# Random-feature linear attention, then windowed attention and gated feed-forward layers

A Trainium2 kernel in raw Bass, and a series of changes to it. Each change is traced through the code, then its result is given.

Phase A computes random-feature attention one batch entry at a time, with each engine running the same `steps` sequence and working on the next, current and previous entry through the `ahead`, `now` and `behind` flags. For each of the L layers, `t_steps` then runs windowed attention in four units per entry, and `in_loop` runs the gated feed-forward part; `phase` separates the phases by `phase_end`. The tensor engine fills eight PSUM banks. The scalar engine does the exponentials, Gelu and many PSUM copies, the vector engine does statistics, maxima and divisions, and GpSimd raises variances and square sums to the power -0.5. Counting semaphores in `A`, `T` and `G` order the hand-overs inside the phases, and buffers with a parity index hold two entries at once.

## The inputs

The reference program's inputs, by name, type and shape:

~~~text
L0_attn_x: float32 [32, 256, 128]
L0_attn_w_qkv: float32 [384, 128]
L0_attn_w_out: float32 [128, 128]
L0_attn_b_out: float32 [128]
L0_attn_random_features: float32 [64, 8]
L0_ffn_wqkv: float32 [2, 128, 1536]
L0_ffn_q_scale: float32 [2, 64]
L0_ffn_k_scale: float32 [2, 64]
L0_ffn_wo: float32 [2, 512, 128]
L0_ffn_ln_g: float32 [2, 128]
L0_ffn_ln_b: float32 [2, 128]
L0_ffn_w1: float32 [2, 128, 682]
L0_ffn_b1: float32 [2, 682]
L0_ffn_w2: float32 [2, 341, 128]
L0_ffn_b2: float32 [2, 128]
~~~

## The kernel

This version passes the check below. Parts that the changes do not touch are left out, as marked.

~~~python
from contextlib import ExitStack
import numpy as np
import concourse.bass as bass
from concourse import mybir
F32 = mybir.dt.float32
BF16 = mybir.dt.bfloat16
ALU = mybir.AluOpType
ACT = mybir.ActivationFunctionType
AX = mybir.AxisListType
P = 128
TPB = 2
ROWS = 257
HEADS_A, DIM_A, FEAT = 16, 8, 64
GH = 8
HEADS, DH, WIN = 8, 64, 64
UH = 4
EPS_LN, EPS_A = 1e-5, 1e-6
MASKED = -2.0 ** 100
def rotary_tables(tokens):
    half = np.arange(0, DH, 2, dtype=np.float32)
    inv = (1.0 / np.power(np.float32(10000.0), half / np.float32(DH))).astype(np.float32)
    t = np.arange(tokens, dtype=np.float32)
# ... lines 23 to 32 left out
def window_masks():
    i = np.arange(WIN)[:, None]
    j = np.arange(WIN)[None, :]
    own = np.where(i < j, MASKED, 0.0)
    before = np.where(i > j, MASKED, 0.0)
    odd = np.concatenate([before, own], 1)
    even = np.concatenate([own, before], 1)
    first = np.concatenate([own, np.full((WIN, WIN), MASKED)], 1)
    both = [np.concatenate([first, odd], 0), np.concatenate([even, odd], 0)]
    return np.ascontiguousarray(np.stack([np.tile(m, (1, UH)) for m in both], 1).astype(np.float32).reshape(P, -1))
def norm_rows():
    neg = np.zeros((72, GH * FEAT), np.float32)
    ones = np.zeros((64, GH), np.float32)
    for h in range(GH):
        neg[64 + h, h * FEAT:(h + 1) * FEAT] = -1.0
        ones[h * DIM_A:(h + 1) * DIM_A, h] = 1.0
    return neg, ones
def build(nc, x, w_qkv, w_out, b_out, rf, wqkv, q_scale, k_scale, wo, ln_g, ln_b, w1, b1, w2, b2, out,
          upto=5):
    B, N, D = x.shape
    assert N == TPB * P and D == P
    L, _, QKV = wqkv.shape
    INNER = QKV // 3
    HID = w2.shape[1]
    HC = (HID + P - 1) // P
    HW = [min(P, HID - c * P) for c in range(HC)]
# ... lines 59 to 64 left out
    ones_c = nc.inline_tensor(ones_np, name="head_ones")
    with ExitStack() as ctx:
        def sb(name, shape, dt=F32):
            return ctx.enter_context(nc.sbuf_tensor(name, shape, dt))
        def sem(name):
            return ctx.enter_context(nc.semaphore(name))
        x1_d = nc.dram_tensor("x1_d", [B, N, D], F32, kind="Internal").ap()
        y_d = [nc.dram_tensor(f"y{n}_d", [B, ROWS, D], F32, kind="Internal").ap() for n in range(2 * L)]
        ident = sb("ident", [P, P])
        ident_b = sb("ident_b", [P, P], BF16)
        zrow = sb("zrow", [B, D])
        half_neg = sb("half_neg", [P, 16])
        tabs = sb("tabs", [P, 4, TPB, DH])
        masks_f = sb("masks_f", [P, TPB, UH * P])
        masks = sb("masks", [P, TPB, UH * P], BF16)
        rfa = sb("rfa", [72, GH * FEAT])
        rfb = sb("rfb", [72, GH * FEAT])
        rfn = sb("rfn", [72, GH * FEAT])
        hones = sb("hones", [64, GH])
        wq_raw = sb("wq_raw", [P, 4, P])
        wT = sb("wT", [P, 4, P])
        bout = sb("bout", [P, D])
        wqkv_s = sb("wqkv_s", [P, L, QKV])
        wo_s = sb("wo_s", [P, L, INNER // P, D])
        w1_s = sb("w1_s", [P, L, 2 * HID])
# ... lines 90 to 95 left out
        pairs = [ctx.enter_context(nc.psum_tensor(f"banks{2 * n}", [P, 1024], F32)) for n in range(4)]
# ... lines 97 to 103 left out
        set_done = sem("set_done")
        set_c = sem("set_c")
        passed = sem("passed")
        n_w = [0]
        def load(eng, dst, src):
            eng.dma_start(dst, src).then_inc(w_in, 16)
            n_w[0] += 16
        block = ctx.enter_context(nc.Block())
        def setup_sync(sp):
# ... lines 113 to 117 left out
            load(sp, wq_raw[:, 3, :], w_out)
            load(sp, rfn[:, :], neg_c.ap() if hasattr(neg_c, "ap") else neg_c)
            load(sp, hones[:, :], ones_c.ap() if hasattr(ones_c, "ap") else ones_c)
            load(sp, bout[:, :], b_out.rearrange("(a d) -> a d", a=1).broadcast_to([P, D]))
            load(sp, tabs[:].rearrange("p a t d -> p (a t d)"), tabs_c.ap() if hasattr(tabs_c, "ap") else tabs_c)
            load(sp, masks_f[:].rearrange("p t d -> p (t d)"), mask_c.ap() if hasattr(mask_c, "ap") else mask_c)
            load(sp, wqkv_s[:], wqkv.rearrange("l p n -> p l n"))
            load(sp, w1_s[:], w1.rearrange("l p n -> p l n"))
# ... lines 126 to 136 left out
                load(sp, b2_s[:, l, :], b2[l:l + 1, :].broadcast_to([P, D]))
                for s, src in enumerate((q_scale, k_scale)):
                    load(sp, scales[:, 2 * l + s, 0, :], src[l:l + 1, :].broadcast_to([P, DH]))
                    load(sp, scales[:, 2 * l + s, 1, 0:DH // 2], src[l:l + 1, DH // 2:DH].broadcast_to([P, DH // 2]))
                    load(sp, scales[:, 2 * l + s, 1, DH // 2:DH], src[l:l + 1, 0:DH // 2].broadcast_to([P, DH // 2]))
            for n in range(2 * L):
                sp.dma_start(y_d[n][:, 0, :], zrow[:, :]).then_inc(zero_out, 16)
        def setup_gpsimd(pool):
            nc.gpsimd.memset(ident[:], 0.0).then_inc(set_c, 1)
            pool.wait_ge(set_c, 1)
            nc.gpsimd.affine_select(out=ident[:], in_=ident[:], compare_op=ALU.not_equal, fill=1.0, base=0,
                                    pattern=[[-1, P]], channel_multiplier=1).then_inc(set_c, 1)
            nc.gpsimd.memset(half_neg[:], -0.5).then_inc(set_c, 1)
        def setup_vector(dve):
            nc.vector.memset(zrow[:], 0.0)
            nc.vector.memset(rfb[:], 0.0).then_inc(set_id, 1)
            dve.wait_ge(set_c, 2)
            nc.vector.tensor_copy(ident_b[:], ident[:]).then_inc(set_done, 1)
            dve.wait_ge(w_in, n_w[0])
            nc.vector.scalar_tensor_tensor(out=rfa[:], in0=rfb[:], scalar=FEAT ** -0.5, in1=rfn[:],
                                           op0=ALU.mult, op1=ALU.add)
            nc.vector.tensor_copy(masks[:], masks_f[:])
            for l in range(L):
                for a in range(4):
                    s = scales[:, 2 * l + a // 2, a % 2, :].unsqueeze(1).broadcast_to([P, TPB, DH])
                    nc.vector.tensor_tensor(ltab[:, l, a], tabs[:, a], s, ALU.mult).then_inc(set_done, 1)
            for c in range(4):
                dve.wait_ge(set_ps, c + 1)
                nc.vector.tensor_copy(wT[:, c, :], bank[c][:, 0:P]).then_inc(set_done, 1)
            nc.vector.memset(kvb[:], 0.0).then_inc(set_done, 1)
            nc.vector.memset(vaug[:], 1.0).then_inc(set_done, 1)
            nc.vector.memset(vt[:], 1.0).then_inc(set_done, 1)
            nc.vector.memset(ve[:], 1.0).then_inc(set_done, 1)
        N_SET = 1 + 4 * L + 4 + 4
        def setup_tensor(pe):
            pe.wait_ge(set_c, 2)
            pe.wait_ge(w_in, n_w[0])
            for c in range(4):
                nc.tensor.transpose(bank[c][:, 0:P], wq_raw[:, c, :], ident[:]).then_inc(set_ps, 1)
        def setup_done(eng):
            eng.wait_ge(set_done, N_SET)
            eng.wait_ge(set_c, 3)
            eng.wait_ge(w_in, n_w[0])
        kvb = sb("kvb", [P, GH, 18])
        vaug = sb("vaug", [P, 2, TPB, HEADS_A, 9])
        only_a = ctx.enter_context(ExitStack())
        def sa(name, shape, dt=F32):
            return only_a.enter_context(nc.sbuf_tensor(name, shape, dt))
        xa = sa("xa", [P, 2, TPB, D])
        a_st = sa("a_st", [P, TPB, 6])
        a_mv = sa("a_mv", [P, TPB, 2])
        a_ve = sa("a_ve", [P, TPB])
        a_rs = sa("a_rs", [P, TPB])
        a_xn = sa("a_xn", [P, TPB, D])
        a_xT = sa("a_xT", [P, N])
        aug = sa("aug", [72, 2, 4, N])
        a_sq = sa("a_sq", [64, 4, N])
        kf = sa("kf", [P, TPB, 2, GH * FEAT])
        qf = sa("qf", [P, GH, N])
        a_rd = sa("a_rd", [P, TPB, HEADS_A])
        a_o = sa("a_o", [P, TPB, D])
        a_oT = sa("a_oT", [P, N])
        a_y = sa("a_y", [P, TPB, D])
        xr = sa("xr", [P, 2, TPB, D])
        a_y2 = sa("a_y2", [P, TPB, D])
        a_rr = sa("a_rr", [P, TPB * HEADS_A])
        a_st2, a_st3 = (sa(f"a_st{k}", [P, TPB, 6]) for k in (2, 3))
        a_mv2, a_mv3 = (sa(f"a_mv{k}", [P, TPB, 2]) for k in (2, 3))
        a_ve2, a_ve3, a_rs2, a_rs3 = (sa(k, [P, TPB]) for k in ("a_ve2", "a_ve3", "a_rs2", "a_rs3"))
        a_x1 = sa("a_x1", [P, 2, TPB, D])
        a_yo = sa("a_yo", [P, 2, TPB, D])
        A = {k: sem("A_" + k) for k in (
            "x_in0", "x_in1", "st", "mv", "ve", "rs", "xn", "xT_ps", "xT", "qk_ps", "v_ps", "sq", "v", "ss_ps",
            "ss", "nrm", "kf_ps", "kf", "qf_ps", "qf", "kv_ps", "kv", "o_ps", "rd", "o", "oT_ps", "oT", "w_ps",
            "y", "xr_in0", "xr_in1", "rs_xn", "mv2", "mv3", "st2", "ve2", "rs2", "yn", "x1", "st3", "ve3", "rs3", "yo", "out0", "out1")}
        only_a.close()
        FT = 2 * TPB
# ... lines 214 to 259 left out
        T = {k: sem("T_" + k) for k in (
# ... lines 261 to 263 left out
        G = {k: sem("F_" + k) for k in (
            "in0", "in1", "st", "mv", "ve", "rs", "xn", "hT_ps", "hT", "g_ps", "a_ps", "g", "u", "yb", "w_ps", "yn",
            "st2", "mv2", "ve2", "rs2", "ln", "o", "out0", "out1")}
        def until(eng, s, v):
            if isinstance(v, int) and v <= 0:
                return
            eng.wait_ge(s, v)
        def apart(eng):
            eng.sem_inc(passed, 1)
        def inv_std(pool, ve, rs, mv, stats_ready, v, ve_sem, rs_sem):
            until(pool, stats_ready, v)
            apart(pool)
            nc.gpsimd.tensor_scalar(ve, mv, EPS_LN, None, ALU.add).then_inc(ve_sem, 1)
            pool.wait_ge(ve_sem, v)
            nc.gpsimd.tensor_tensor(rs, ve, half_neg[:, 0:ve.shape[-1]], ALU.pow).then_inc(rs_sem, 1)
        def stats(dve, src, st, mv, tiles, st_sem, v, mv_sem):
            for t in range(tiles):
                nc.vector.bn_stats(st[:, t, :], src[:, t, :]).then_inc(st_sem, 1)
            dve.wait_ge(st_sem, v)
            apart(dve)
            for t in range(tiles):
                i = nc.vector.bn_aggr(mv[:, t, :], st[:, t, :])
            i.then_inc(mv_sem, 1)
        def normal(dst, src, mv, rs, t):
            return nc.vector.tensor_scalar(dst[:, t, :], src[:, t, :], mv[:, t, 0:1], rs[:, t:t + 1],
                                           ALU.subtract, ALU.mult)
        def steps(eng, step):
            step(-1, True, False, False)
            step(0, True, True, False)
            step(1, True, True, True)
            step(2, True, True, True)
            with eng.Fori(3, B - 2, 2) as i:
                step(i, True, True, True)
                step(i + 1, True, True, True, odd=False)
            step(B - 1, False, True, True)
            step(B, False, False, True)
        def par_of(i, odd):
            return i % 2 if isinstance(i, int) else int(odd)
        def a_sync(sp, i, ahead, now, behind, odd=True):
            p = par_of(i, odd)
            if ahead:
                until(sp, A["xn"], i)
                sp.dma_start(xa[:, 1 - p], x[bass.ds(i + 1, 1)].rearrange("b (t p) d -> p (b t) d", p=P)
# ... lines 307 to 310 left out
                sp.dma_start(xr[:, 1 - p], x[bass.ds(n, 1)].rearrange("b (t p) d -> p (b t) d", p=P)
                             ).then_inc(A[f"xr_in{1 - p}"], 16)
                sp.wait_ge(A["x1"], n + 1)
                sp.dma_start(x1_d[bass.ds(n, 1)].rearrange("b (t p) d -> p (b t) d", p=P), a_x1[:, 1 - p]
                             ).then_inc(A[f"out{1 - p}"], 16)
                sp.wait_ge(A["yo"], n + 1)
                sp.dma_start(y_d[0][bass.ds(n, 1), 1:ROWS, :].rearrange("b (t p) d -> p (b t) d", p=P), a_yo[:, 1 - p]
                             ).then_inc(A[f"out{1 - p}"], 16)
        def a_pool(pool, i, ahead, now, behind, odd=True):
            p = par_of(i, odd)
            if ahead:
                inv_std(pool, a_ve[:], a_rs[:], a_mv[:, :, 1], A["mv"], i + 2, A["ve"], A["rs"])
            if behind:
                n = i - 1
                inv_std(pool, a_ve2[:], a_rs2[:], a_mv2[:, :, 1], A["mv2"], n + 1, A["ve2"], A["rs2"])
                pool.wait_ge(A["yn"], n + 1)
                pool.wait_ge(A[f"xr_in{1 - p}"], 16 * half_count(n))
                until(pool, A[f"out{1 - p}"], 32 * (half_count(n) - 1))
                nc.gpsimd.tensor_tensor(a_x1[:, 1 - p], a_y2[:], xr[:, 1 - p], ALU.add).then_inc(A["x1"], 1)
                inv_std(pool, a_ve3[:], a_rs3[:], a_mv3[:, :, 1], A["mv3"], n + 1, A["ve3"], A["rs3"])
        def a_act(act, i, ahead, now, behind, odd=True):
            p = par_of(i, odd)
            if behind:
                n = i - 1
                until(act, A["kv_ps"], n)
# ... lines 336 to 342 left out
            if behind:
                until(act, A["o_ps"], n)
                act.wait_ge(A["qf_ps"], 2 * n + 1)
                nc.scalar.activation(qf[:, 0:4].rearrange("p j n -> p (j n)"), psA[0], ACT.Exp).then_inc(A["qf"], 1)
            if now:
                for c in range(2):
# ... lines 349 to 351 left out
                    if c == 0:
                        until(act, A["qf_ps"], 2 * (i - 1))
                    nc.scalar.copy(aug[0:64, p, 2 * c:2 * c + 2, :].rearrange("p g n -> p (g n)"),
                                   bank[4 + c][0:64, :]).then_inc(A["sq"], 1)
            if behind:
                act.wait_ge(A["qf_ps"], 2 * n + 2)
                nc.scalar.activation(qf[:, 4:8].rearrange("p j n -> p (j n)"), psA[1], ACT.Exp).then_inc(A["qf"], 1)
            if now:
                act.wait_ge(A["v_ps"], i + 1)
                until(act, A["kv_ps"], i - 1)
                nc.scalar.copy(vaug[:, p, :, :, 0:DIM_A].rearrange("p t h d -> p (t h) d"),
                               bank[6][:, N:2 * N].rearrange("p (h d) -> p h d", d=DIM_A)).then_inc(A["v"], 1)
            if behind:
                act.wait_ge(A["oT_ps"], n + 1)
                nc.scalar.copy(a_oT[:], bank[6][:, 0:N]).then_inc(A["oT"], 1)
            if now:
                for c in range(2):
                    act.wait_ge(A["ss_ps"], 2 * i + c + 1)
                    nc.scalar.activation(aug[64:72, p, 2 * c:2 * c + 2, :].rearrange("p g n -> p (g n)"),
                                         bank[4 + c][64:72, :], ACT.Sqrt).then_inc(A["nrm"], 1)
        def a_pe(pe, i, ahead, now, behind, odd=True):
            p = par_of(i, odd)
            n = i - 1
            if behind:
                pe.wait_ge(A["nrm"], 2 * (n + 1))
                for t in range(TPB):
                    until(pe, A["qf"], 2 * n - 1 + t)
                    for g in range(2):
                        m = nc.tensor.matmul(bank[2 * t + g][:], aug[:, 1 - p, 2 + g, t * P:(t + 1) * P], rfa[:],
                                             start=True, stop=True)
                    m.then_inc(A["kf_ps"], 1)
            if now:
                pe.wait_ge(A["rs_xn"], i + 1)
                until(pe, A["y"], i - 1)
                until(pe, A["v"], i)
                for t in range(TPB):
                    m = nc.tensor.transpose(bank[6][:, t * P:(t + 1) * P], a_xn[:, t, :], ident[:])
                m.then_inc(A["xT_ps"], 1)
            if behind:
                for g in range(2):
                    pe.wait_ge(A["kf"], 2 * n + 1 + g)
                    for j in range(4):
                        m = nc.tensor.matmul(bank[2 * g + j // 2][:, (j % 2) * N:(j % 2 + 1) * N],
                                             rfa[:, j * P:(j + 1) * P], aug[:, 1 - p, g, :], start=True, stop=True)
                    m.then_inc(A["qf_ps"], 1)
                    if g == 0 and now:
                        pe.wait_ge(A["xT"], i + 1)
                        until(pe, A["nrm"], 2 * i)
                        a_qk(pe)
            if now:
                if not behind:
                    pe.wait_ge(A["xT"], i + 1)
                    until(pe, A["nrm"], 2 * i)
                    a_qk(pe)
                for t in range(TPB):
                    m = nc.tensor.matmul(bank[6][:, N + t * P:N + (t + 1) * P], a_xT[:, t * P:(t + 1) * P],
                                         wT[:, 2, :], start=True, stop=True)
                m.then_inc(A["v_ps"], 1)
            if behind:
                pe.wait_ge(A["kf"], 2 * n + 2)
                pe.wait_ge(A["v"], n + 1)
                until(pe, A["o"], n)
                for j in range(GH):
                    for t in range(TPB):
                        m = nc.tensor.matmul(bank[7][:, 18 * j:18 * j + 18],
# ... lines 417 to 420 left out
            if now:
                pe.wait_ge(A["sq"], 2 * i + 2)
                apart(pe)
                for c in range(2):
                    nc.tensor.matmul(bank[4 + c][64:72, :], hones[:], a_sq[:, 2 * c:2 * c + 2, :].rearrange(
                        "p g n -> p (g n)"), start=True, stop=True).then_inc(A["ss_ps"], 1)
            if behind:
                pe.wait_ge(A["kv"], n + 1)
# ... lines 429 to 434 left out
                pe.wait_ge(A["o"], n + 1)
                pe.wait_ge(A["v"], i + 1 if now else i)
                for t in range(TPB):
                    m = nc.tensor.transpose(bank[6][:, t * P:(t + 1) * P], a_o[:, t, :], ident[:])
# ... lines 439 to 444 left out
        def a_qk(pe):
            for c in range(2):
                for g in range(2):
                    m = nc.tensor.matmul(bank[4 + c][0:64, g * N:(g + 1) * N], wT[:, c, 64 * g:64 * g + 64], a_xT[:],
                                         start=True, stop=True)
                m.then_inc(A["qk_ps"], 1)
        def a_dve(dve, i, ahead, now, behind, odd=True):
            p = par_of(i, odd)
            n = i - 1
            if ahead:
                dve.wait_ge(A[f"x_in{1 - p}"], 16 * half_count(i + 1))
                until(dve, A["rs"], i + 1)
                stats(dve, xa[:, 1 - p], a_st, a_mv, TPB, A["st"], 2 * (i + 2), A["mv"])
            if behind:
                dve.wait_ge(A["kv_ps"], n + 1)
                until(dve, A["o_ps"], n)
                for r in range(2):
                    j = nc.vector.tensor_copy(
                        kvb[64 * r:64 * r + 64, :, 9 * r:9 * r + 9],
                        bank[7][64 * r:64 * r + 64, 0:144].rearrange("p (j c) -> p j c", c=18)[:, :, 9 * r:9 * r + 9])
                j.then_inc(A["kv"], 1)
            if ahead:
                dve.wait_ge(A["rs"], i + 2)
                until(dve, A["xT_ps"], i + 1)
                for t in range(TPB):
                    j = normal(a_xn, xa[:, 1 - p], a_mv, a_rs, t)
                    if t == TPB - 1:
                        j.then_inc(A["rs_xn"], 1)
                dve.wait_ge(A["rs_xn"], i + 2)
                dve.sem_inc(A["xn"], 1)
            if behind:
                o = bank[7][:, 160:448].rearrange("p (h c) -> p h c", c=9)
                rd = a_rd[:].rearrange("p t h -> p (t h)")
                dve.wait_ge(A["o_ps"], n + 1)
# ... lines 479 to 483 left out
                nc.vector.tensor_tensor(a_o[:].rearrange("p t (h d) -> p (t h) d", d=DIM_A), o[:, :, 0:8],
                                        a_rr[:].unsqueeze(2).broadcast_to([P, 2 * HEADS_A, DIM_A]), ALU.mult
                                        ).then_inc(A["o"], 1)
                dve.wait_ge(A["w_ps"], n + 1)
# ... lines 488 to 497 left out
                stats(dve, a_x1[:, 1 - p], a_st3, a_mv3, TPB, A["st3"], 2 * (n + 1), A["mv3"])
                dve.wait_ge(A["rs3"], n + 1)
                until(dve, A[f"out{1 - p}"], 32 * (half_count(n) - 1))
                for t in range(TPB):
                    j = normal(a_yo[:, 1 - p], a_x1[:, 1 - p], a_mv3, a_rs3, t)
                j.then_inc(A["yo"], 1)
        def half_count(n):
            return n // 2 + 1
        MASK_FIRST = True
# ... lines 507 to 521 left out
        def t_store(sp, l, i, odd=True):
            b = i - 1
            n = l * B + b
            sp.wait_ge(T["yn"], 2 * (n + 1))
            sp.dma_start(y_d[2 * l + 1][bass.ds(b, 1), 1:ROWS, :].rearrange("b (t p) d -> p (b t) d", p=P), yn[:]
                         ).then_inc(T["out"], 16)
        def t_pool(pool, l, i, now, behind, odd=True):
            p = par_of(i, odd)
            if now:
                n = l * B + i
                for t in range(TPB):
                    pool.wait_ge(T["ss"], 2 * n + t + 1)
                    apart(pool)
                    nc.gpsimd.tensor_scalar(ss[:, p, t, :], ss[:, p, t, :], 1e-24, None, ALU.max
                                            ).then_inc(T["ssm"], 1)
                    pool.wait_ge(T["ssm"], 2 * n + t + 1)
                    until(pool, T["p"], 4 * (n - 1))
                    nc.gpsimd.tensor_tensor(rr[:, p, t, :], ss[:, p, t, :], half_neg[:], ALU.pow
                                            ).then_inc(T["rr"], 1)
                    pool.wait_ge(T["q"], 2 * n + t + 1)
                    rotary(nc.gpsimd, pool, qraw[:, t, :], m1q, m2q, qrot[:, t, :], l, 0, t, T["qm"],
                           2 * (2 * n + t + 1), T["qT_ps"], 2 * (n - 1) + t + 1 if not isinstance(n, int) or n else 0,
                           T["qrot"])
        def rotary(on, eng, src, m1, m2, dst, l, a, t, m_sem, m_count, read_sem, read_count, done):
            s3 = src.rearrange("p (h d) -> p h d", d=DH)
            s4 = src.rearrange("p (h c d) -> p h c d", c=2, d=DH // 2)
            d4 = m2[:].rearrange("p (h c d) -> p h c d", c=2, d=DH // 2)
            cos = ltab[:, l, a, t, :].unsqueeze(1).broadcast_to([P, HEADS, DH])
            on.tensor_tensor(m1[:].rearrange("p (h d) -> p h d", d=DH), s3, cos, ALU.mult)
            for c in range(2):
                sin = ltab[:, l, a + 1, t, 32 * c:32 * c + 32].unsqueeze(1).broadcast_to([P, HEADS, DH // 2])
                on.tensor_tensor(d4[:, :, c, :], s4[:, :, 1 - c, :], sin, ALU.mult).then_inc(m_sem, 1)
            eng.wait_ge(m_sem, m_count)
            until(eng, read_sem, read_count)
            on.tensor_tensor(dst, m1[:], m2[:], ALU.add).then_inc(done, 1)
        def t_act(act, l, i, now, behind, odd=True):
            p = par_of(i, odd)
            n1 = l * B + i
            n = n1 - 1
            def exps(u):
                act.wait_ge(T["nb"], 4 * n + u + 1)
                until(act, T["pT_ps"], 4 * n + u - 1)
                for j in range(UH):
                    h = 2 * j + u % 2
                    e = nc.scalar.activation(pr[:, u % 2, j, :], bank[u % 2][:, j * P:(j + 1) * P], ACT.Exp,
                                             bias=nb[:, u % 2, j:j + 1], scale=rr[:, 1 - p, u // 2, h:h + 1])
                e.then_inc(T["p"], 1)
            def qk_in(t):
                act.wait_ge(T["q_ps"], 2 * n1 + t + 1)
                until(act, T["qrot"], 2 * (n1 - 1) + t + 1 if not isinstance(n1, int) or n1 else 0)
                nc.scalar.copy(qraw[:, t, :], bank[6 + t][:])
                until(act, T["ss"], 2 * n1 + t)
                nc.scalar.activation(sq[:, 0:INNER], bank[6 + t][:], ACT.Square).then_inc(T["q"], 1)
                act.wait_ge(T["k_ps"], 2 * n1 + t + 1)
                until(act, T["kn"], 2 * (n1 - 1) + t + 1 if not isinstance(n1, int) or n1 else 0)
                nc.scalar.copy(kraw[:, t, :], bank[7 - t][:])
                nc.scalar.activation(sq[:, INNER:], bank[7 - t][:], ACT.Square).then_inc(T["k"], 1)
            def v_in(t):
                act.wait_ge(T["v_ps"], 2 * n1 + t + 1)
                until(act, T["o_ps"], 4 * (n1 - 1))
                v = bank[6 + t][:].rearrange("p (h d) -> p h d", d=DH)
                nc.scalar.copy(vt[:, p, t, :, 0:DH], v)
                r = 64 * (1 - t)
                nc.scalar.copy(ve[r:r + 64, p, :, 0:DH], v[r:r + 64]).then_inc(T["v"], 1)
# ... lines 586 to 619 left out
                act.wait_ge(T["oT_ps"], 2 * n + 2)
                nc.scalar.copy(oT[:, 1].rearrange("p j n -> p (j n)"), bank[2][:]).then_inc(T["oT"], 1)
        def t_dve(dve, l, i, now, behind, odd=True):
            p = par_of(i, odd)
            n1 = l * B + i
            n = n1 - 1
            def peak(u):
                dve.wait_ge(T["s_ps"], 4 * n + u + 1)
                nc.vector.tensor_reduce(mx[:, u % 2, :], bank[u % 2][:].rearrange("p (j k) -> p j k", k=P), AX.X,
                                        ALU.max).then_inc(T["mx"], 1)
                dve.wait_ge(T["mx"], 4 * n + u + 1)
                until(dve, T["p"], 4 * n + u - 1)
                nc.vector.scalar_tensor_tensor(out=nb[:, u % 2, :], in0=mx[:, u % 2, :], scalar=-1.0,
                                               in1=rr[:, 1 - p, u // 2, u % 2:HEADS:2], op0=ALU.mult, op1=ALU.mult
                                               ).then_inc(T["nb"], 1)
            def turned(u):
                dve.wait_ge(T["pT_ps"], 4 * n + u + 1)
                until(dve, T["o_ps"], 4 * n + u - 1)
                nc.vector.tensor_copy(pT[:, 0].rearrange("p j n -> p (j n)"), bank[2][:]).then_inc(T["pTa"], 1)
            def divide(u):
                o = bank[4 + u % 2][:, 0:UH * (DH + 1)].rearrange("p (j d) -> p j d", d=DH + 1)
                dve.wait_ge(T["o_ps"], 4 * n + u + 1)
                nc.vector.reciprocal(rl[:, u % 2, :], o[:, :, DH]).then_inc(T["rl"], 1)
                dve.wait_ge(T["rl"], 4 * n + u + 1)
                until(dve, T["oT_ps"], 2 * (n - 1) + u // 2 + 1)
                nc.vector.tensor_tensor(ot[:, u // 2].rearrange("p (j c d) -> p j c d", c=2, d=DH)[:, :, u % 2, :],
                                        o[:, :, 0:DH], rl[:, u % 2, :].unsqueeze(2).broadcast_to([P, UH, DH]),
                                        ALU.mult).then_inc(T["o"], 1)
            def squares(t):
                dve.wait_ge(T["k"], 2 * n1 + t + 1)
                nc.vector.tensor_reduce(ss[:, p, t, :], sq[:].rearrange("p (h d) -> p h d", d=DH), AX.X, ALU.add
                                        ).then_inc(T["ss"], 1)
            def keys(t):
                dve.wait_ge(T["rr"], 2 * n1 + t + 1)
                until(dve, T["krot"], 2 * n1 + t)
                nc.vector.tensor_tensor(kn[:].rearrange("p (h d) -> p h d", d=DH),
                                        kraw[:, t, :].rearrange("p (h d) -> p h d", d=DH),
                                        rr[:, p, t, HEADS:].unsqueeze(2).broadcast_to([P, HEADS, DH]), ALU.mult
                                        ).then_inc(T["kn"], 1)
                dve.wait_ge(T["kn"], 2 * n1 + t + 1)
                rotary(nc.vector, dve, kn[:], m1k, m2k, krot[:, t, :], l, 2, t, T["km"], 2 * (2 * n1 + t + 1),
                       T["kT_ps"], 2 * (n1 - 1) + t + 1 if not isinstance(n1, int) or n1 else 0, T["krot"])
            def residual(t):
                if t == 0:
                    dve.wait_ge(T[f"y_in{1 - p}"], 16 * half_count(n))
                    until(dve, T["out"], 16 * n)
                dve.wait_ge(T["w_ps"], 2 * n + t + 1)
                nc.vector.tensor_tensor(yn[:, t, :], yt[:, 1 - p, t, :], bank[3][:, 0:D], ALU.add
                                        ).then_inc(T["yn"], 1)
# ... lines 669 to 697 left out
        def t_pe(pe, l, i, now, behind, odd=True):
# ... lines 699 to 701 left out
            def turn(src, t, b, into):
                for j in range(4):
                    m = nc.tensor.transpose(bank[b][:, j * P:(j + 1) * P], src[:, t, j * P:(j + 1) * P], ident[:])
                m.then_inc(into, 1)
# ... lines 706 to 719 left out
            def scores(u):
# ... lines 721 to 724 left out
                nc.tensor.matmul(b[:], ident_b[:], masks[:, t, :], start=True, stop=False, skip_group_check=True)
                for j in range(UH):
                    r, c = 64 * (u % 2), j
                    own = kT[r:r + 64, c, 1 - t, :]
                    for w in range(2):
# ... lines 730 to 733 left out
                        elif t == 0:
                            nc.tensor.matmul(o[:, 0:64], q, own[:, 0:64], start=False, stop=True,
                                             skip_group_check=True)
                        else:
                            both = kT[r:r + 64, c, :, :].rearrange("p t (w k) -> p (t w) k", k=64)[:, 0:4:3, :]
                            nc.tensor.matmul(o, q, both, start=False, stop=True, skip_group_check=True)
                m.then_inc(T["s_ps"], 1)
            def turn_p(u):
                pe.wait_ge(T["p"], 4 * n + u + 1)
                b = (2, 3, 2, 2)[u]
                if u == 0:
                    pe.wait_ge(T["hT"], 2 * n1 + 1 if now else 2 * n1)
                elif u == 1:
                    pe.wait_ge(T["hT"], 2 * n1 + 2 if now else 2 * n1)
                elif u == 2:
                    pe.wait_ge(T["pTa"], 2 * n + 1)
                else:
                    pe.wait_ge(T["pTa"], 2 * n + 2)
                for j in range(UH):
                    m = nc.tensor.transpose(bank[b][:, j * P:(j + 1) * P], pr[:, u % 2, j, :], ident[:])
                m.then_inc(T["pT_ps"], 1)
            def weigh(u):
                t, b = u // 2, bank[4 + u % 2]
                pe.wait_ge(T["pTb" if u % 2 else "pTa"], 2 * n + u // 2 + 1)
                pe.wait_ge(T["v"], 2 * n + 2)
                until(pe, T["o"], 4 * n + u - 1)
                apart(pe)
                for j in range(UH):
                    h = 2 * j + u % 2
                    o = b[:, j * (DH + 1):(j + 1) * (DH + 1)]
                    if t == 0:
                        nc.tensor.matmul(o[0:64], pT[0:64, u % 2, j, 0:64], vt[0:64, 1 - p, 0, h, :],
                                         start=True, stop=True)
                    else:
                        nc.tensor.matmul(o[0:64], pT[:, u % 2, j, 0:64], ve[:, 1 - p, h, :], start=True, stop=True)
                    m = nc.tensor.matmul(o[64:128], pT[:, u % 2, j, 64:128], vt[:, 1 - p, t, h, :],
                                         start=True, stop=True)
                m.then_inc(T["o_ps"], 1)
            def turn_o(t):
                pe.wait_ge(T["o"], 4 * n + 2 * t + 2)
                if t == 0:
                    pe.wait_ge(T["pTb"], 2 * n + 1)
                else:
                    pe.wait_ge(T["pTb"], 2 * n + 2)
                turn(ot, t, 3 - t, T["oT_ps"])
            def out_project(t):
                pe.wait_ge(T["oT"], 2 * n + t + 1)
                if t == 1:
                    pe.wait_ge(T["yn"], 2 * n + 1)
                for c in range(4):
                    m = nc.tensor.matmul(bank[3][:, 0:D], oT[:, t, c, :], wo_s[:, l, c, :],
                                         start=(c == 0), stop=(c == 3))
                m.then_inc(T["w_ps"], 1)
            if behind:
                for t in range(TPB):
                    pe.wait_ge(T["qrot"], 2 * n + t + 1)
                    if t == 0:
                        until(pe, T["oT"], 2 * n)
                    else:
                        pe.wait_ge(T["qT"], 2 * n + 1)
                    turn(qrot, t, 2, T["qT_ps"])
# ... lines 795 to 831 left out
        def t_steps(eng, step):
            step(0, True, False)
            step(1, True, True)
            step(2, True, True)
            with eng.Fori(3, B - 2, 2) as i:
                step(i, True, True)
                step(i + 1, True, True, odd=False)
            step(B - 1, True, True)
            step(B, False, True)
        M = B // 2
# ... lines 842 to 860 left out
        def f_in_count(l, i):
            return 96 * (M // 2 * l) + (96 if l < L - 1 else 128) * half_count(i)
# ... lines 863 to 875 left out
        def f_pool(pool, l, i, odd=False):
            p = par_of(i, odd)
            m = l * M + i
            inv_std(pool, f_ve[:], f_rs[:], f_mv[:, :, 1], G["mv"], m + 1, G["ve"], G["rs"])
            until(pool, G["yn"], m - 1)
            nc.gpsimd.tensor_tensor(f_yb[:, p], f_y[:, p], b2_s[:, l, :].unsqueeze(1).broadcast_to([P, FT, D]),
                                    ALU.add).then_inc(G["yb"], 1)
        def f_pool_end(pool, l, i, odd=False):
            if l == L - 1:
                p = par_of(i, odd)
                inv_std(pool, f_ve2[:], f_rs2[:], f_mv2[:, :, 1], G["mv2"], i + 1, G["ve2"], G["rs2"])
                pool.wait_ge(G["ln"], i + 1)
                until(pool, G[f"out{p}"], 32 * (M // 2 * l) + 32 * (half_count(i) - 1))
                nc.gpsimd.tensor_tensor(f_o[:, p], f_ln[:], f_x1[:, p], ALU.add).then_inc(G["o"], 1)
        def f_act(act, l, i, odd=False):
            m = l * M + i
            for c in range(HC):
                w = HW[c]
                act.wait_ge(G["g_ps"], HC * m + c + 1)
                until(act, G["u"], HC * m + c - 1)
                nc.scalar.activation(f_g[0:w, c % 2, :], bank[2 + c % 2][0:w, :], ACT.Gelu,
                                     bias=b1_s[0:w, l, 1, c:c + 1]).then_inc(G["g"], 1)
        def f_dve_in(dve, l, i, odd=False):
            p = par_of(i, odd)
            m = l * M + i
            dve.wait_ge(G[f"in{p}"], f_in_count(l, i))
            until(dve, G["rs"], m)
            stats(dve, f_h[:, p], f_st, f_mv, FT, G["st"], FT * (m + 1), G["mv"])
            dve.wait_ge(G["rs"], m + 1)
            until(dve, G["hT_ps"], m)
            for t in range(FT):
                j = normal(f_xn, f_h[:, p], f_mv, f_rs, t)
            j.then_inc(G["xn"], 1)
        def f_dve_turned(dve, l, i, odd=False):
            p = par_of(i, odd)
            m = l * M + i
            dve.wait_ge(G["hT_ps"], m + 1)
            until(dve, G["a_ps"], HC * (m - 1))
            nc.vector.tensor_scalar(f_hT[:, p, :], bank[0][:], lngb[:, l, 0:1], lngb[:, l, 1:2], ALU.mult, ALU.add
                                    ).then_inc(G["hT"], 1)
        def f_dve_gate(dve, l, i, odd=False):
            p = par_of(i, odd)
            m = l * M + i
            until(dve, G["w_ps"], m - 1)
            for c in range(HC):
                w = HW[c]
                dve.wait_ge(G["g"], HC * m + c + 1)
                dve.wait_ge(G["a_ps"], HC * m + c + 1)
                nc.vector.scalar_tensor_tensor(out=f_u[0:w, p, c, :], in0=bank[4 + c % 2][0:w, :],
                                               scalar=b1_s[0:w, l, 0, c:c + 1], in1=f_g[0:w, c % 2, :],
                                               op0=ALU.add, op1=ALU.mult).then_inc(G["u"], 1)
        def f_dve_out(dve, l, i, odd=False):
            p = par_of(i, odd)
# ... lines 929 to 946 left out
        def f_pe_turn(pe, l, i, odd=False):
            m = l * M + i
            pe.wait_ge(G["xn"], m + 1)
            until(pe, G["hT"], m)
            for t in range(FT):
                j = nc.tensor.transpose(bank[0][:, t * P:(t + 1) * P], f_xn[:, t, :], ident[:])
            j.then_inc(G["hT_ps"], 1)
# ... lines 954 to 966 left out
        def f_pe_down(pe, l, i, odd=False):
            p = par_of(i, odd)
            m = l * M + i
            pe.wait_ge(G["u"], HC * (m + 1))
            until(pe, G["yn"], m - 1)
            for t in range(FT):
                for c in range(HC):
                    j = nc.tensor.matmul(bank[6 + p][:, t * P:(t + 1) * P], f_u[0:HW[c], p, c, t * P:(t + 1) * P],
                                         w2_s[0:HW[c], l, c, :], start=(c == 0), stop=(c == HC - 1))
            j.then_inc(G["w_ps"], 1)
        def in_loop(eng, first, body, last):
            first()
            body(1, True)
            body(2, False)
            with eng.Fori(3, M - 2, 2) as i:
                body(i, True)
                body(i + 1, False)
            last()
        def phase(eng, k):
            eng.wait_ge(phase_end, k)
# ... lines 987 to 996 left out
                def t_step(i, now, behind, odd=True):
                    t_sync(sp, l, i, now, behind, odd)
                    if behind:
                        t_store(sp, l, i, odd)
# ... lines 1001 to 1004 left out
                def both(i, odd=False):
                    f_sync(sp, l, i + 1, not odd)
                    f_store(sp, l, i, odd)
# ... lines 1008 to 1021 left out
                def both(i, odd=False):
                    f_pool(pool, l, i + 1, not odd)
                    f_pool_end(pool, l, i, odd)
# ... lines 1025 to 1027 left out
        def _(act):
            setup_done(act)
            steps(act, lambda *a, **k: a_act(act, *a, **k))
            for l in range(L):
                phase(act, 2 * l + 1)
                t_steps(act, lambda *a, **k: t_act(act, l, *a, **k))
                phase(act, 2 * l + 2)
                in_loop(act, lambda: f_act(act, l, 0), lambda i, odd: f_act(act, l, i, odd),
                        lambda: f_act(act, l, M - 1))
        @block.vector
        def _(dve):
# ... lines 1039 to 1041 left out
            for l in range(L):
                phase(dve, 2 * l + 1)
                t_steps(dve, lambda *a, **k: t_dve(dve, l, *a, **k))
                phase(dve, 2 * l + 2)
                def both(i, odd=False, ahead=True):
                    if ahead:
                        f_dve_in(dve, l, i + 1, not odd)
                    f_dve_gate(dve, l, i, odd)
                    if ahead:
                        f_dve_turned(dve, l, i + 1, not odd)
                    f_dve_out(dve, l, i, odd)
# ... lines 1053 to 1055 left out
        def _(pe):
# ... lines 1057 to 1059 left out
            for l in range(L):
                phase(pe, 2 * l + 1)
                t_steps(pe, lambda *a, **k: t_pe(pe, l, *a, **k))
                phase(pe, 2 * l + 2)
                def both(i, odd=False, ahead=True):
                    f_pe_up(pe, l, i, odd)
                    if ahead:
                        f_pe_turn(pe, l, i + 1, not odd)
                    f_pe_down(pe, l, i, odd)
                in_loop(pe, lambda: (f_pe_turn(pe, l, 0), both(0)), both, lambda: both(M - 1, True, ahead=False))
_INS = ["L0_attn_x", "L0_attn_w_qkv", "L0_attn_w_out", "L0_attn_b_out", "L0_attn_random_features", "L0_ffn_wqkv",
        "L0_ffn_q_scale", "L0_ffn_k_scale", "L0_ffn_wo", "L0_ffn_ln_g", "L0_ffn_ln_b", "L0_ffn_w1", "L0_ffn_b1",
        "L0_ffn_w2", "L0_ffn_b2"]
def kernel(**inputs):
# ... lines 1074 to 1079 left out
    for name in _INS:
        a = _np.ascontiguousarray(inputs[name])
        arrays[f"in_{name}"] = a
        args.append(nc.dram_tensor(f"in_{name}", a.shape, _mybir.dt.from_np(a.dtype), kind="ExternalInput").ap())
    shape = inputs["L0_attn_x"].shape
    args.append(nc.dram_tensor("out_0", shape, _mybir.dt.float32, kind="ExternalOutput").ap())
# ... lines 1086 to 1089 left out
~~~

## The check

Each version is built for the chip and then run in the instruction-level simulator with its race detector on. The run must end, and the outputs must be finite and agree with the reference within bounds. A version can fail by a data race (a PSUM bank conflict among them), a semaphore race, a deadlock, NaN or inf, wrong values, a read of memory that it has not written, or a refusal by the build. The simulator fills memory that was never written with NaN and refuses most reads of bytes that still belong to an earlier tile.

## Change 1, to the kernel above

~~~diff
--- before.py
+++ after.py
@@ -629,8 +629,9 @@
                                         ALU.max).then_inc(T["mx"], 1)
                 dve.wait_ge(T["mx"], 4 * n + u + 1)
                 until(dve, T["p"], 4 * n + u - 1)
+                h = UH * (u % 2)
                 nc.vector.scalar_tensor_tensor(out=nb[:, u % 2, :], in0=mx[:, u % 2, :], scalar=-1.0,
-                                               in1=rr[:, 1 - p, u // 2, u % 2:HEADS:2], op0=ALU.mult, op1=ALU.mult
+                                               in1=rr[:, 1 - p, u // 2, h:h + UH], op0=ALU.mult, op1=ALU.mult
                                                ).then_inc(T["nb"], 1)
             def turned(u):
                 dve.wait_ge(T["pT_ps"], 4 * n + u + 1)
@@ -642,7 +643,8 @@
                 nc.vector.reciprocal(rl[:, u % 2, :], o[:, :, DH]).then_inc(T["rl"], 1)
                 dve.wait_ge(T["rl"], 4 * n + u + 1)
                 until(dve, T["oT_ps"], 2 * (n - 1) + u // 2 + 1)
-                nc.vector.tensor_tensor(ot[:, u // 2].rearrange("p (j c d) -> p j c d", c=2, d=DH)[:, :, u % 2, :],
+                c = UH * DH * (u % 2)
+                nc.vector.tensor_tensor(ot[:, u // 2, c:c + UH * DH].rearrange("p (j d) -> p j d", d=DH),
                                         o[:, :, 0:DH], rl[:, u % 2, :].unsqueeze(2).broadcast_to([P, UH, DH]),
                                         ALU.mult).then_inc(T["o"], 1)
             def squares(t):
~~~

The change makes `peak` read four adjacent head columns of `rr` for `nb` instead of every second one, and makes `divide` write its four heads to adjacent column blocks of `ot`. Two things are to be checked: whether the `nb` so formed is a valid bias for the exponentials in `exps`, and whether the head order in `ot` matches the rows of `wo_s` that `out_project` multiplies.

`peak` forms `nb` as -1 times `mx` times an `rr` column, one value per partition and block `j`. For odd `u` the columns are now 4 to 7, while `exps` still scales by `h = 2 * j + u % 2`. `nb` is added to all 128 scores of a row and block, so it multiplies every exponential there by one factor. `divide` takes its divisor from `o[:, :, DH]`, the column of `vt` and `ve` that their memset left at 1.0, so the row sum carries the same factor. As an offset `nb` cancels.

`weigh` puts head `2 * j + u % 2` in block `j`. The `(j c d)` view stored it at column 64 * (2j + u % 2) of `ot`, and the kernel's `wo_s` serves that order. The new store uses column 256 * (u % 2) + 64j: heads 0, 2, 4, 6 go to blocks 0 to 3, and heads 1, 3, 5, 7 to blocks 4 to 7.

`out_project` still multiplies 128-column group `c` by `wo_s[:, l, c, :]`. Only heads 0 and 7 meet their own rows; the other six are projected by another head's weights, and `residual` adds that sum.

Verdict: it gives wrong values.

Result: the version gave wrong values.

~~~text
output 0 (32, 256, 128): relative error 8.296e-02 (under 2e-2 is asked for); farthest at (18, 97, 80): -2.7167577743530273 for -1.6925222873687744
~~~

## Change 2, to the kernel above

~~~diff
--- before.py
+++ after.py
@@ -74,6 +74,7 @@
         ident_b = sb("ident_b", [P, P], BF16)
         zrow = sb("zrow", [B, D])
         half_neg = sb("half_neg", [P, 16])
+        half_pos = sb("half_pos", [P, 1024])
         tabs = sb("tabs", [P, 4, TPB, DH])
         masks_f = sb("masks_f", [P, TPB, UH * P])
         masks = sb("masks", [P, TPB, UH * P], BF16)
@@ -146,7 +147,8 @@
             pool.wait_ge(set_c, 1)
             nc.gpsimd.affine_select(out=ident[:], in_=ident[:], compare_op=ALU.not_equal, fill=1.0, base=0,
                                     pattern=[[-1, P]], channel_multiplier=1).then_inc(set_c, 1)
-            nc.gpsimd.memset(half_neg[:], -0.5).then_inc(set_c, 1)
+            nc.gpsimd.memset(half_neg[:], -0.5)
+            nc.gpsimd.memset(half_pos[:], 0.5).then_inc(set_c, 1)
         def setup_vector(dve):
             nc.vector.memset(zrow[:], 0.0)
             nc.vector.memset(rfb[:], 0.0).then_inc(set_id, 1)
@@ -191,6 +193,7 @@
         a_xT = sa("a_xT", [P, N])
         aug = sa("aug", [72, 2, 4, N])
         a_sq = sa("a_sq", [64, 4, N])
+        a_ss = sa("a_ss", [72, 4 * N])
         kf = sa("kf", [P, TPB, 2, GH * FEAT])
         qf = sa("qf", [P, GH, N])
         a_rd = sa("a_rd", [P, TPB, HEADS_A])
@@ -320,6 +323,15 @@
             p = par_of(i, odd)
             if ahead:
                 inv_std(pool, a_ve[:], a_rs[:], a_mv[:, :, 1], A["mv"], i + 2, A["ve"], A["rs"])
+            if now:
+                pool.wait_ge(A["ss"], 2 * (i + 1))
+                until(pool, A["qf_ps"], 2 * (i - 1))
+                pool.wait_ge(A["rs"], i + 2 if ahead else i + 1)
+                if not ahead:
+                    pool.wait_ge(A["rs3"], i - 1)
+                nc.gpsimd.tensor_tensor(aug[64:72, p].rearrange("p a n -> p (a n)"), a_ss[64:72, :],
+                                        half_pos[64:72, :], ALU.pow).then_inc(A["nrm"], 1)
+                pool.wait_ge(A["nrm"], i + 1)
             if behind:
                 n = i - 1
                 inv_std(pool, a_ve2[:], a_rs2[:], a_mv2[:, :, 1], A["mv2"], n + 1, A["ve2"], A["rs2"])
@@ -364,16 +376,11 @@
             if behind:
                 act.wait_ge(A["oT_ps"], n + 1)
                 nc.scalar.copy(a_oT[:], bank[6][:, 0:N]).then_inc(A["oT"], 1)
-            if now:
-                for c in range(2):
-                    act.wait_ge(A["ss_ps"], 2 * i + c + 1)
-                    nc.scalar.activation(aug[64:72, p, 2 * c:2 * c + 2, :].rearrange("p g n -> p (g n)"),
-                                         bank[4 + c][64:72, :], ACT.Sqrt).then_inc(A["nrm"], 1)
         def a_pe(pe, i, ahead, now, behind, odd=True):
             p = par_of(i, odd)
             n = i - 1
             if behind:
-                pe.wait_ge(A["nrm"], 2 * (n + 1))
+                pe.wait_ge(A["nrm"], n + 1)
                 for t in range(TPB):
                     until(pe, A["qf"], 2 * n - 1 + t)
                     for g in range(2):
@@ -396,12 +403,12 @@
                     m.then_inc(A["qf_ps"], 1)
                     if g == 0 and now:
                         pe.wait_ge(A["xT"], i + 1)
-                        until(pe, A["nrm"], 2 * i)
+                        until(pe, A["ss"], 2 * i)
                         a_qk(pe)
             if now:
                 if not behind:
                     pe.wait_ge(A["xT"], i + 1)
-                    until(pe, A["nrm"], 2 * i)
+                    until(pe, A["ss"], 2 * i)
                     a_qk(pe)
                 for t in range(TPB):
                     m = nc.tensor.matmul(bank[6][:, N + t * P:N + (t + 1) * P], a_xT[:, t * P:(t + 1) * P],
@@ -463,6 +470,12 @@
                         kvb[64 * r:64 * r + 64, :, 9 * r:9 * r + 9],
                         bank[7][64 * r:64 * r + 64, 0:144].rearrange("p (j c) -> p j c", c=18)[:, :, 9 * r:9 * r + 9])
                 j.then_inc(A["kv"], 1)
+            if now:
+                until(dve, A["nrm"], i)
+                for c in range(2):
+                    dve.wait_ge(A["ss_ps"], 2 * i + c + 1)
+                    nc.vector.tensor_copy(a_ss[64:72, 512 * c:512 * c + 512], bank[4 + c][64:72, :]
+                                          ).then_inc(A["ss"], 1)
             if ahead:
                 dve.wait_ge(A["rs"], i + 2)
                 until(dve, A["xT_ps"], i + 1)
~~~

The change replaces the `Sqrt` activation into `aug[64:72]` by a vector copy of the sums to `a_ss` and one GpSimd power with `half_pos`. Two things are to be checked: whether every wait on `A["nrm"]` and `A["ss"]` names a count that its producer reaches without a cycle between engines, and whether `a_ss`, `aug[64:72]` and banks 4 and 5 are overwritten only after their last readers finish.

`A["ss"]` gains two counts per step with `now` and `A["nrm"]` one. GpSimd asks for `2 * (i + 1)` of `ss`, all from steps up to `i`. `pe.wait_ge(A["nrm"], n + 1)` and `until(dve, A["nrm"], i)` both ask for `i`, the powers of earlier steps. Within a step GpSimd produces `rs` before it waits on `ss`. After its statistics, the vector queue copies `kvb`, then `a_ss`, and only then waits on `rs` at `i + 2`. The tensor queue issues the bank 7 sums and the `ss_ps` matmuls before it waits on `kv`. The scalar queue gains no wait. No wait leads back to itself.

`a_ss` is rewritten after `nrm` reaches `i`, when all earlier powers are done. Half `p` of `aug` was last read for entry `i - 2`; `qf_ps` at `2 * (i - 1)` marks its last matmul, and the Trainium skill's TensorE page says matmuls complete in program order. Before `a_qk` reuses banks 4 and 5, `ss` at `2 * i` covers the vector reads, and the previous step's wait on `sq` covered the scalar reads. In bank 6, `until(pe, A["v"], i)` holds the transposes behind the `vaug` copy.

Verdict: it passes the check.

Result: the version passed the check.

## Change 3, on top of change 2

~~~diff
--- before.py
+++ after.py
@@ -772,7 +772,7 @@
                 until(pe, T["o"], 4 * n + u - 1)
                 apart(pe)
                 for j in range(UH):
-                    h = 2 * j + u % 2
+                    h = UH * (u % 2) + j
                     o = b[:, j * (DH + 1):(j + 1) * (DH + 1)]
                     if t == 0:
                         nc.tensor.matmul(o[0:64], pT[0:64, u % 2, j, 0:64], vt[0:64, 1 - p, 0, h, :],
~~~

The change makes `weigh` take the value heads of unit `u` from `vt` and `ve` as four adjacent heads instead of every second head. Two things are to be checked: whether head `h` of `vt` and `ve` is the head whose probabilities lie in `pT[:, u % 2, j]`, and whether the place in `ot` where `divide` stores the result agrees with the rows of `wo_s`.

`turn` transposes blocks of 128 columns, two heads of 64 each, and `scores(u)` reads `kT` at `r, c = 64 * (u % 2), j`. Block `j` therefore holds the scores of head 2j + u % 2, and `exps` scales it by `h = 2 * j + u % 2`. `turn_p` transposes `pr[:, u % 2, j, :]` block by block, so `pT[:, u % 2, j]` belongs to that head. `v_in` fills `vt` and `ve` through `"p (h d) -> p h d"`, so their index is the plain head number. The new index is 4 * (u % 2) + j. Probabilities of heads 0, 2, 4, 6 now weight values 0, 1, 2, 3, and those of 1, 3, 5, 7 weight values 4, 5, 6, 7. The pairs agree only for heads 0 and 7.

`divide` stores block `j` at column 64 * (2j + u % 2) of `ot`, the place whose `wo_s` rows serve head 2j + u % 2. That place is right for the probabilities, not for the values. The ones column is 1 in every head, so the divisors are intact and the results finite. Six of eight blocks still carry another head's values into `out_project`.

Verdict: it gives wrong values.

Result: the version gave wrong values.

~~~text
output 0 (32, 256, 128): relative error 9.798e-02 (under 2e-2 is asked for); farthest at (11, 3, 23): -0.8134100437164307 for -2.0763089656829834
~~~
